# Hash-routed token block, then shared and top-two routed expert feed-forward layer

A Trainium2 kernel in Tile, and a series of changes to it. Each change is traced through the code, then its result is given.

`run` opens `tc.manual_schedule` over five engines, so each engine takes its instructions in written order, and tracked accesses to tiles and DRAM tensors place the waits between them. `hash_plan` sorts the tokens into 19 blocks of 128. `attention` pipelines those blocks through normalisation and two products of split float32r operands, and GpSimd scatters the rows into `x1d` and `x2d`. `mlp` then walks 92 slots: 11 shared weight chunks over the first 1024 rows, 24 routed chunks, and the 11 shared chunks over the other 1024 rows. Each slot runs one `up_unit`, while `load_chunk` and `step` bring in and split weights two chunks ahead, `more_logits` advances the router logits, and `fills` holds the routing, gather and combine work due in that slot.

## The inputs

The reference program's inputs, by name, type and shape:

~~~text
x: float32 [4, 512, 512]
itok_BxS_13_99985: int32 [4, 512]
ctx_2048: float32 [4, 512, 512]
L0_ffn_router: float32 [512, 8]
L0_ffn_w_up_gate: float32 [8, 512, 704]
L0_ffn_w_down: float32 [8, 352, 512]
L0_ffn_shared_w_up_gate: float32 [512, 2816]
L0_ffn_shared_w_down: float32 [1408, 512]
~~~

## The kernel

This version passes the check below.

~~~python
from collections import defaultdict
from contextlib import ExitStack
import numpy as np
import concourse.bass as bass
import concourse.tile as tile
from concourse import mybir
from concourse.masks import make_identity
F32 = mybir.dt.float32
FR = mybir.dt.float32r
F16 = mybir.dt.float16
I32 = mybir.dt.int32
AF = mybir.ActivationFunctionType
ALU = mybir.AluOpType
AX = mybir.AxisListType
PSUM = bass.MemoryType.PSUM
DRAM = bass.MemoryType.DRAM
T, D = 2048, 512
NT = T // 128
KD = D // 128
NH = 4
NX = (T + NH * 127) // 128
VE = 25000 // NH
EPS = 1e-5
PAST = 4096.0
NE, CAP = 8, 640
TE = CAP // 128
NSL = NE * TE
NSC = 11
GROUP = 3
RW = D + 4
NV = 5
VS = 4
VD = 2
LSTART = 1
PLAN = 14
def split(nc, hi, lo, src):
    nc.scalar.copy(hi, src)
    nc.vector.tensor_tensor(lo, src, hi.bitcast(F32), ALU.subtract)
def mm3(nc, out, a, b, start, stop):
    ah, al = a
    bh, bl = b
    nc.tensor.matmul(out=out, lhsT=al, rhs=bh, start=start, stop=False)
    nc.tensor.matmul(out=out, lhsT=ah, rhs=bl, start=False, stop=False)
    nc.tensor.matmul(out=out, lhsT=ah, rhs=bh, start=False, stop=stop)
def rows_at(idx):
    return bass.IndirectOffsetOnAxis(ap=idx, axis=0)
class Kernel:
    def __init__(self, tc):
        self.tc, self.nc = tc, tc.nc
    def consts(self, pool):
        nc = self.nc
        iota_i = pool.tile([128, 128], I32, name="iota_i")
        nc.gpsimd.iota(iota_i, [[1, 128]], base=0, channel_multiplier=0)
        part_i = pool.tile([128, 1], I32, name="part_i")
        nc.gpsimd.iota(part_i, [[1, 1]], base=0, channel_multiplier=1)
        tok_i = pool.tile([128, NT], I32, name="tok_i")
        nc.gpsimd.iota(tok_i, [[128, NT]], base=1, channel_multiplier=1)
        self.ones = pool.tile([128, 128], F16, name="ones")
        nc.gpsimd.memset(self.ones, 1.0)
        self.zero = pool.tile([128, NE * NT], F32, name="zero")
        nc.gpsimd.memset(self.zero, 0.0)
        self.mark = pool.tile([1, 1], F32, name="mark")
        self.mhalf = pool.tile([128, 1], F32, name="mhalf")
        nc.gpsimd.memset(self.mhalf, -0.5)
        self.ident = pool.tile([128, 128], F32, name="ident")
        make_identity(nc, self.ident)
        self.iota = pool.tile([128, 128], F16, name="iota")
        nc.vector.tensor_copy(self.iota, iota_i)
        part = pool.tile([128, 1], F32, name="part")
        nc.vector.tensor_copy(part, part_i)
        self.tok1 = pool.tile([128, NT], F32, name="tok1")
        nc.vector.tensor_copy(self.tok1, tok_i)
        self.tri = pool.tile([128, 128], F16, name="tri")
        nc.vector.tensor_scalar(self.tri, self.iota, part, None, ALU.is_gt)
    def gather(self, out, src, idx):
        self.nc.gpsimd.indirect_dma_start(out=out, out_offset=None, in_=src, in_offset=rows_at(idx))
    def scatter(self, dst, idx, src, key, limit=None):
        kw = {} if limit is None else dict(bounds_check=limit, oob_is_err=False)
        self.nc.gpsimd.memset(self.mark, 0.0)
        i = self.nc.gpsimd.indirect_dma_start(out=dst, out_offset=rows_at(idx), in_=src, in_offset=None, **kw).ins
        self.tc.declare_no_dep(i, group=key, reason="rows of a permutation")
        self.tc.add_to_no_dep_group(key, i)
    def halves(self, p, pos, s):
        V = self.nc.vector
        out = []
        for k, (op, v) in enumerate(((ALU.bitwise_and, 127), (ALU.logical_shift_right, 7))):
            i = p.tile([128, NT], I32, name=f"hvi{k}{s}")
            V.tensor_scalar(i, pos, v, None, op)
            f = p.tile([128, NT], F16, name=f"hvf{k}{s}")
            V.tensor_copy(f, i)
            out.append(f)
        return out
    def one_hots(self, big, lo, hi, vals, w):
        V, n, io = self.nc.vector, len(vals), self.iota
        c = NT * 128
        a = big[:, 0:c].rearrange("p (j m) -> p j m", m=128)
        b0 = big[:, c : c + NT * w].rearrange("p (j m) -> p j m", m=w)
        c += NT * w
        b = big[:, c : c + NT * n * w].rearrange("p (j n m) -> p j n m", n=n, m=w)
        sh = [128, NT, w]
        V.tensor_tensor(
            b0, io[:, 0:w].unsqueeze(1).to_broadcast(sh), hi.unsqueeze(2).to_broadcast(sh), ALU.is_equal
        )
        for i, v in enumerate(vals):
            self.nc.gpsimd.tensor_tensor(b[:, :, i, :], b0, v.unsqueeze(2).to_broadcast(sh), ALU.mult)
        sh = [128, NT // 2, 128]
        for i in range(2):
            j = bass.ts(i, NT // 2)
            V.tensor_tensor(
                a[:, j, :], io.unsqueeze(1).to_broadcast(sh), lo[:, j].unsqueeze(2).to_broadcast(sh), ALU.is_equal
            )
        return a, b
    def invert(self, tab, ab, first, last):
        a, b = ab
        for j in range(NT):
            self.nc.tensor.matmul(
                out=tab, lhsT=a[:, j, :], rhs=b[:, j], start=first and j == 0, stop=last and j == NT - 1
            )
    def transpose(self, src):
        t = self.ps["tp"].tile([128, KD, 128], F32, name="tps", tag="tp")
        for k in range(KD):
            self.nc.tensor.transpose(t[:, k, :], src[:, bass.ts(k, 128)], self.ident)
        return t
    def hash_plan(self, p, keep, big, ti):
        nc, V, zero = self.nc, self.nc.vector, self.zero
        ge = p.tile([128, NH + 1, NT], F32, name="ge")
        nc.gpsimd.memset(ge[:, 0, :], 1.0)
        nc.gpsimd.memset(ge[:, NH, :], 0.0)
        for e in range(1, NH):
            V.tensor_scalar(ge[:, e, :], ti, float(VE * e), None, ALU.is_ge)
        sh = [128, NH, NT]
        oh = p.tile(sh, F32, name="oh")
        V.tensor_tensor(oh, ge[:, 0:NH, :], ge[:, 1 : NH + 1, :], ALU.subtract)
        cp = p.tile([128, NH], F32, name="cp")
        V.tensor_reduce(cp, oh, AX.X, ALU.add)
        cph = p.tile([128, NH], F16, name="cph")
        V.tensor_copy(cph, cp)
        pp = self.ps["mm"].tile([128, 2, NH], F32, name="pp", tag="mm")
        nc.tensor.matmul(out=pp[:, 0, :], lhsT=self.tri, rhs=cph, start=True, stop=True)
        nc.tensor.matmul(out=pp[:, 1, :], lhsT=self.ones, rhs=cph, start=True, stop=True)
        run = p.tile(sh, F32, name="run")
        V.tensor_tensor_scan(
            run.rearrange("p e j -> p (e j)"), oh.rearrange("p e j -> p (e j)"),
            zero[:, 0 : NH * NT], 0.0, ALU.add, ALU.add,
        )
        own = p.tile([128, NH], F32, name="own")
        V.tensor_tensor(own, cp, run[:, :, NT - 1], ALU.subtract)
        ro = p.tile(sh, F32, name="ro")
        V.tensor_tensor(ro, run, oh, ALU.subtract)
        nt = p.tile([128, NH], I32, name="nt")
        V.tensor_scalar(nt, pp[:, 1, :], 127.0, None, ALU.add)
        nti = p.tile([128, NH], I32, name="nti")
        V.tensor_scalar(nti, nt, 7, None, ALU.logical_shift_right)
        ntf = p.tile([128, NH], F32, name="ntf")
        V.tensor_copy(ntf, nti)
        en = p.tile([128, NH], F32, name="en")
        V.tensor_tensor_scan(en, ntf, zero[:, 0:NH], 0.0, ALU.add, ALU.add)
        st = p.tile([128, NH], F32, name="st")
        V.tensor_tensor(st, en, ntf, ALU.subtract)
        b1 = p.tile([128, NH], F32, name="b1")
        V.tensor_tensor(b1, own, pp[:, 0, :], ALU.add)
        b2 = p.tile([128, NH], F32, name="b2")
        V.scalar_tensor_tensor(b2, st, 128.0, b1, ALU.mult, ALU.add)
        def place(b, name):
            s = p.tile(sh, F32, name=name + "s")
            V.tensor_tensor(s, ro, b.unsqueeze(2).to_broadcast(sh), ALU.add)
            m = p.tile(sh, F32, name=name + "m")
            V.tensor_tensor(m, s, oh, ALU.mult)
            f = self.const.tile([128, NT], F32, name=name)
            V.tensor_reduce(f, m.rearrange("p e j -> p j e"), AX.X, ALU.add)
            return f
        posf = place(b2, "pos")
        pos = p.tile([128, NT], I32, name="posi")
        V.tensor_copy(pos, posf)
        lo, hi = self.halves(p, pos, "x")
        ec = p.tile([128, NH], F32, name="ec")
        V.tensor_tensor_scan(ec, pp[:, 1, :], zero[:, 0:NH], 1.0, ALU.add, ALU.add)
        es = p.tile([128, NH], F32, name="es")
        V.tensor_tensor(es, ec, pp[:, 1, :], ALU.subtract)
        b3 = p.tile([128, NH], F32, name="b3")
        V.tensor_tensor(b3, es, b1, ALU.add)
        self.rank1 = place(b3, "rank1")
        tab = self.ps["mm"].tile([128, 2, NX], F32, name="tab", tag="mm")
        ab = self.one_hots(big, lo, hi, (self.tok1, self.rank1), NX)
        self.invert(tab, ab, True, True)
        self.tokf = keep.tile([128, NX], F32, name="tokf")
        V.tensor_scalar(self.tokf, tab[:, 0, :], -1.0, 0.0, ALU.add, ALU.max)
        self.gidx = keep.tile([128, NX], I32, name="gidx")
        V.tensor_copy(self.gidx, self.tokf)
        yield
        pad = p.tile([128, NX], F32, name="pad")
        V.tensor_scalar(pad, tab[:, 1, :], 0.0, PAST, ALU.is_equal, ALU.mult)
        self.sidx = keep.tile([128, NX], I32, name="sidx")
        V.scalar_tensor_tensor(self.sidx, tab[:, 1, :], -1.0, pad, ALU.add, ALU.add)
        ex = p.tile([1, NX], F32, name="ex1")
        V.tensor_scalar(ex, self.iota[0:1, 0:NX], st[0:1, 1:2], None, ALU.is_ge)
        for e in range(2, NH):
            e2 = p.tile([1, NX], F32, name=f"ex{e}")
            V.scalar_tensor_tensor(e2, self.iota[0:1, 0:NX], st[0:1, e : e + 1], ex, ALU.is_ge, ALU.add)
            ex = e2
        self.ei = keep.tile([1, NX], I32, name="ei")
        V.tensor_copy(self.ei, ex)
        yield
    def norm_stats(self, pool, src):
        nc = self.nc
        st = pool.tile([128, 6], F32, name="st")
        nc.vector.bn_stats(st, src)
        mv = pool.tile([128, 2], F32, name="mv")
        nc.vector.bn_aggr(mv, st)
        ve = pool.tile([128, 1], F32, name="ve")
        nc.vector.tensor_scalar(ve, mv[:, 1:2], EPS, None, ALU.add)
        rs = pool.tile([128, 1], F32, name="rs")
        nc.gpsimd.tensor_tensor(rs, ve, self.mhalf, ALU.pow)
        return mv, rs
    def norm_apply(self, out, src, stats):
        mv, rs = stats
        self.nc.vector.tensor_scalar(out, src, mv[:, 0:1], rs, ALU.subtract, ALU.mult)
    def attention(self, x, tok, ctx, each):
        nc, tc, ps = self.nc, self.tc, self.ps
        with ExitStack() as es:
            def pool(name, bufs):
                return es.enter_context(tc.tile_pool(name=name, bufs=bufs))
            keep, wp = pool("keep", 1), pool("w", 1)
            xp5, xp2, sp, tp, tp1 = pool("xp5", 5), pool("xp2", 2), pool("sp", 4), pool("tp", 2), pool("tp1", 1)
            v = [dict() for _ in range(NX)]
            def ok(f):
                return lambda j, *a: f(j, *a) if 0 <= j < NX else None
            @ok
            def load(j):
                v[j]["x"] = xp5.tile([128, D], F32, name="xt")
                self.gather(v[j]["x"], x, self.gidx[:, j : j + 1])
            @ok
            def stats1(j):
                v[j]["s1"] = self.norm_stats(sp, v[j]["x"])
            @ok
            def apply1(j):
                v[j]["n"] = xp2.tile([128, D], F32, name="xn")
                self.norm_apply(v[j]["n"], v[j]["x"], v[j]["s1"])
            @ok
            def turn(j, src):
                v[j][src + "P"] = self.transpose(v[j][src])
            @ok
            def parts(j, src):
                h = tp.tile([128, KD, 128], FR, name=src + "h")
                l = tp.tile([128, KD, 128], FR, name=src + "l")
                split(nc, h, l, v[j][src + "P"])
                v[j][src + "T"] = (h, l)
            def product(j, src, pool):
                h, l = v[j][src + "T"]
                e = v[j]["e"]
                o = ps[pool].tile([128, D], F32, name="o", tag=pool)
                for k in range(KD):
                    r = (wks[k][:, 0, bass.ds(e, 1), :], wks[k][:, 1, bass.ds(e, 1), :])
                    mm3(nc, o, (h[:, k, :], l[:, k, :]), r, k == 0, k == KD - 1)
                return o
            @ok
            def up(j):
                v[j]["e"] = nc.tensor.value_load(self.ei[0:1, j : j + 1], min_val=0, max_val=NH - 1)
                v[j]["u"] = product(j, "n", "mm")
            @ok
            def gate(j):
                g = tp1.tile([128, D], F32, name="g")
                nc.scalar.activation(g, v[j]["u"], AF.Silu)
                v[j]["h"] = tp1.tile([128, D], F32, name="h")
                nc.vector.tensor_tensor(v[j]["h"], g, v[j]["u"], ALU.mult)
            @ok
            def down(j):
                y = product(j, "h", "out")
                v[j]["x1"] = xp2.tile([128, D], F32, name="x1")
                nc.vector.tensor_tensor(v[j]["x1"], v[j]["x"], y, ALU.add)
            @ok
            def stats2(j):
                v[j]["s2"] = self.norm_stats(sp, v[j]["x1"])
            @ok
            def apply2(j):
                x2 = xp2.tile([128, RW], F32, name="x2")
                nc.scalar.copy(x2[:, D:RW], self.tokf[:, j : j + 1].to_broadcast([128, RW - D]))
                self.norm_apply(x2[:, 0:D], v[j]["x1"], v[j]["s2"])
                self.scatter(self.x2d, self.sidx[:, j : j + 1], x2, "x2d", T - 1)
            @ok
            def store1(j):
                self.scatter(self.x1d, self.sidx[:, j : j + 1], v[j]["x1"], "x1d", T - 1)
            ti = keep.tile([128, NT], I32, name="ti")
            nc.sync.dma_start(out=ti, in_=tok)
            wks, wst = [], []
            for k in range(KD):
                if k % 2 == 0:
                    s = self.xT.tile([128, 2, NH, D], F32, name="wst", tag="xT")
                wst.append(s[:, k % 2])
                wks.append(wp.tile([128, 2, NH, D], FR, name=f"wk{k}"))
                nc.sync.dma_start(out=wst[k], in_=ctx[k])
            def cut_hi(k):
                for e in range(0, NH, 2):
                    nc.scalar.copy(wks[k][:, 0, e : e + 2], wst[k][:, e : e + 2])
            def cut_lo(eng, k, e, n=1):
                c = slice(e, e + n)
                eng.tensor_tensor(wks[k][:, 1, c], wst[k][:, c], wks[k][:, 0, c].bitcast(F32), ALU.subtract)
            V, P = nc.vector, nc.gpsimd
            with tc.tile_pool(name="plan", bufs=1) as p:
                for k in range(KD):
                    cut_hi(k)
                big = self.upw.tile([128, NT * (128 + 3 * NX)], F16, name="big", tag="up")
                plan = self.hash_plan(p, keep, big, ti)
                next(plan)
                for j in range(4):
                    load(j)
                cut_lo(V, 0, 0, 2)
                next(plan)
                cut_lo(V, 0, 2, 2)
                stats1(0)
                cut_lo(P, 3, 0)
                cut_lo(V, 1, 0, 2)
                apply1(0)
                turn(0, "n")
                cut_lo(V, 1, 2, 2)
                parts(0, "n")
                cut_lo(P, 3, 1)
                cut_lo(V, 2, 0, 2)
                cut_lo(V, 2, 2, 2)
                cut_lo(V, 3, 2, 2)
                stats1(1)
                apply1(1)
            for j in range(NX + 2):
                parts(j - 1, "h")
                up(j)
                stats2(j - 2)
                stats1(j + 2)
                gate(j)
                apply2(j - 2)
                turn(j + 1, "n")
                parts(j + 1, "n")
                apply1(j + 2)
                store1(j - 2)
                load(j + 4)
                down(j - 1)
                turn(j, "h")
                each(j)
    def load_chunk(self):
        nc = self.nc
        i = len(self.weights)
        if i == len(self.chunks):
            return
        src, wid = self.chunks[i]
        n = KD * 2 * wid
        w = self.stage.tile([128, n + D], F32, name="wc", tag="stage")
        nc.sync.dma_start(out=w, in_=src)
        up = self.upw.tile([128, 2, n], FR, name="wu", tag="up")
        dn = self.dnw.tile([128, 2, D], FR, name="wd", tag="dn")
        m = n // 2
        self.steps += [
            lambda: split(nc, dn[:, 0], dn[:, 1], w[:, n : n + D]),
            lambda: split(nc, up[:, 0, 0:m], up[:, 1, 0:m], w[:, 0:m]),
            lambda: split(nc, up[:, 0, m:n], up[:, 1, m:n], w[:, m:n]),
        ]
        self.weights.append((up.rearrange("p s (k m) -> p s k m", k=KD), dn, wid))
    def step(self, n=1):
        for _ in range(min(n, len(self.steps))):
            self.steps.pop(0)()
    def up_unit(self, w, xs, between):
        nc = self.nc
        up, _, wid = w
        n = xs.shape[3]
        gu = []
        for s in range(2):
            o = self.ps["mm"].tile([wid, n], F32, name="gu", tag="mm")
            for k in range(KD):
                c = bass.ds(s * wid, wid)
                mm3(nc, o, (up[:, 0, k, c], up[:, 1, k, c]), (xs[:, 0, k, :], xs[:, 1, k, :]), k == 0, k == KD - 1)
            gu.append(o)
        g = self.tmp.tile([wid, n], F32, name="g", tag="g")
        nc.scalar.activation(g, gu[0], AF.Silu)
        h = self.tmp.tile([wid, n], F32, name="hf", tag="h")
        nc.vector.tensor_tensor(h, g, gu[1], ALU.mult)
        between()
        hs = self.hp.tile([wid, 2, n], FR, name="hs", tag="hs")
        split(nc, hs[:, 0], hs[:, 1], h)
        return hs
    def down_tile(self, ws, hs, t):
        o = self.ps["out"].tile([128, D], F32, name="dout", tag="out")
        c = bass.ts(t, 128)
        for i, (w, h) in enumerate(zip(ws, hs)):
            d = w[1][0 : w[2]]
            mm3(self.nc, o, (h[:, 0, c], h[:, 1, c]), (d[:, 0], d[:, 1]), i == 0, i == len(ws) - 1)
        return o
    def new_row(self):
        return self.row.tile([128, RW], F32, name="row", tag="row")
    def x2_row(self, j):
        r = self.new_row()
        self.nc.sync.dma_start(out=r, in_=self.x2d[bass.ts(j, 128), :])
        return r
    def x_block(self, n, pool=None):
        return (pool or self.xT).tile([128, 2, KD, n], FR, name="xs", tag="xT")
    def fill(self, xs, t, r):
        c = bass.ts(t, 128)
        split(self.nc, xs[:, 0, :, c], xs[:, 1, :, c], self.transpose(r))
    def logits(self):
        nc = self.nc
        rows = {i: self.x2_row(i) for i in range(2)}
        sums, puts = [], []
        for j in range(NT):
            if j + 2 < NT:
                rows[j + 2] = self.x2_row(j + 2)
            r = rows.pop(j)
            lt = self.ltp.tile([128, NE], F32, name="lt")
            nc.scalar.copy(self.tokc[:, j : j + 1], r[:, D : D + 1])
            for e in range(NV):
                scr = self.tmp.tile([128, D], F32, name="scr", tag="scr0")
                nc.vector.tensor_tensor_reduce(
                    scr, r[:, 0:D], self.rt[:, e, :], 1.0, 0.0, ALU.mult, ALU.add, lt[:, e : e + 1]
                )
                if NV + e < NE:
                    scr = self.tmp.tile([128, D], F32, name="scr", tag="scr1", bufs=2)
                    nc.gpsimd.tensor_tensor(scr, r[:, 0:D], self.rt[:, NV + e, :], ALU.mult)
                    for s, o in sums:
                        nc.scalar.activation(s, s, AF.Identity, accum_out=o)
                    sums = [(scr, lt[:, NV + e : NV + e + 1])]
                if e == 1 and puts:
                    self.scatter(self.lgd, *puts.pop())
                yield
            puts.append((self.tokc[:, j : j + 1], lt, "lgd"))
        for s, o in sums:
            nc.scalar.activation(s, s, AF.Identity, accum_out=o)
        self.scatter(self.lgd, *puts.pop())
    def route_plan(self, p, keep):
        S = [128, NT, NE]
        nc, V, tc = self.nc, self.nc.vector, self.tc
        def new(name, shape=S, dt=F32):
            return p.tile(shape, dt, name=name, tag=name)
        def wide(a):
            return a.unsqueeze(2).to_broadcast(S)
        lg = new("lg")
        nc.sync.dma_start(out=lg, in_=self.lgd.rearrange("(j p) e -> p j e", p=128))
        w8i = new("w8i", [128, NE], I32)
        nc.gpsimd.iota(w8i, [[-1, NE]], base=NE, channel_multiplier=0)
        yield
        w8 = new("w8", [128, NE])
        V.tensor_copy(w8, w8i)
        w8b = w8.unsqueeze(1).to_broadcast(S)
        ohs, tops = [], []
        cur = lg
        for k in range(2):
            m = new(f"m{k}", [128, NT])
            V.tensor_reduce(m, cur, AX.X, ALU.max)
            eq = new("eq")
            V.tensor_tensor(eq, cur, wide(m), ALU.is_equal)
            ca = new("ca")
            V.tensor_tensor(ca, eq, w8b, ALU.mult)
            s = new(f"s{k}", [128, NT])
            V.tensor_reduce(s, ca, AX.X, ALU.max)
            oh = new(f"oh{k}")
            V.tensor_tensor(oh, w8b, wide(s), ALU.is_equal)
            if k == 0:
                nx = new("nx")
                V.scalar_tensor_tensor(nx, oh, -3.0e38, cur, ALU.mult, ALU.add)
                cur = nx
            ohs.append(oh)
            tops.append((m, s))
        dl = new("dl", [128, NT])
        V.tensor_tensor(dl, tops[1][0], tops[0][0], ALU.subtract)
        oh = new("oh", [128, NE, NT], F16)
        V.tensor_tensor(oh.rearrange("p e j -> p j e"), ohs[0], ohs[1], ALU.add)
        yield
        q = self.ps["tp"].tile([128, 2, NE, NT], F32, name="q", tag="tp")
        nc.tensor.matmul(out=q[:, 0], lhsT=self.tri, rhs=oh, start=True, stop=True)
        nc.tensor.matmul(out=q[:, 1], lhsT=self.ones, rhs=oh, start=True, stop=True)
        ex = new("ex", [128, NT])
        nc.scalar.activation(ex, dl, AF.Exp)
        den = new("den", [128, NT])
        V.tensor_scalar(den, ex, 1.0, None, ALU.add)
        cw = [new("cw0", [128, NT]), new("cw1", [128, NT])]
        V.reciprocal(cw[0], den)
        V.tensor_tensor(cw[1], ex, cw[0], ALU.mult)
        tot = new("tot", [128, NE, NT])
        V.tensor_copy(tot, q[:, 1])
        run = new("run", [128, NE, NT])
        V.tensor_tensor_scan(
            run.rearrange("p e j -> p (e j)"), tot.rearrange("p e j -> p (e j)"), self.zero, 0.0, ALU.add, ALU.add
        )
        off = new("off", [128, NE])
        V.tensor_tensor(off[:, 0:1], run[:, 0, 0:1], run[:, 0, 0:1], ALU.subtract)
        V.tensor_copy(off[:, 1:NE], run[:, 0 : NE - 1, NT - 1])
        pe = new("pe", [128, NE, NT])
        V.tensor_tensor(pe, run, tot, ALU.subtract)
        pf = new("pf", [128, NE, NT])
        V.tensor_tensor(pf, pe, off.unsqueeze(2).to_broadcast([128, NE, NT]), ALU.subtract)
        pg = new("pg", [128, NE, NT])
        V.tensor_tensor(pg, pf, q[:, 0], ALU.add)
        pej = pg.rearrange("p e j -> p j e")
        ct = new("ct", [128, NT, 4])
        abs_ = []
        for k in range(2):
            yield
            pp = new("pp")
            V.tensor_tensor(pp, ohs[k], pej, ALU.mult)
            pos = new("pos", [128, NT])
            V.tensor_reduce(pos, pp, AX.X, ALU.add)
            ok = new("ok", [128, NT])
            V.tensor_scalar(ok, pos, float(CAP), None, ALU.is_lt)
            eb = new("eb", [128, NT])
            V.tensor_scalar(eb, tops[k][1], -float(CAP), float(CAP * NE), ALU.mult, ALU.add)
            sf = new("sf", [128, NT])
            V.scalar_tensor_tensor(sf, pos, float(CAP - 1), eb, ALU.min, ALU.add)
            ci = new(f"ci{k}", [128, NT], I32)
            V.tensor_copy(ci, sf)
            V.tensor_copy(ct[:, :, k], sf)
            V.tensor_tensor(ct[:, :, 2 + k], cw[k], ok, ALU.mult)
            tv = new("tv", [128, NT])
            V.tensor_tensor(tv, self.rank1, ok, ALU.mult)
            lo, hi = self.halves(p, ci, f"r{k}")
            n = NT * (128 + 2 * NSL)
            abs_.append(self.one_hots(self.big[:, k * n : (k + 1) * n], lo, hi, (tv,), NSL))
        nc.sync.dma_start(out=self.ctd.rearrange("(j p) e -> p j e", p=128), in_=ct)
        yield
        tab = self.ps["tp"].tile([128, NSL], F32, name="tab", tag="tp")
        for k in range(2):
            self.invert(tab, abs_[k], k == 0, k == 1)
        self.ridx = keep.tile([128, NSL], I32, name="ridx")
        V.tensor_scalar(self.ridx, tab, -1.0, 0.0, ALU.add, ALU.max)
    def mlp(self, first_x, router, out):
        nc, tc = self.nc, self.tc
        with ExitStack() as es:
            def pool(name, bufs):
                return es.enter_context(tc.tile_pool(name=name, bufs=bufs))
            keep = pool("keep2", 1)
            xr = pool("xr", 2)
            acp = pool("acc", 8)
            self.hp, self.tmp, yrow, self.ltp = pool("hp", 8), pool("tmp", 1), pool("yrow", 2), pool("ltp", 3)
            rpl = pool("rpl", 1)
            acc = {}
            fills = defaultdict(list)
            self.tokc = keep.tile([128, NT], I32, name="tokc")
            self.rt = xr.tile([128, NE, D], F32, name="rt", tag="xr")
            nc.sync.dma_start(out=self.rt, in_=router.partition_broadcast(128))
            def shared_done(s):
                def f(t, o, first, last):
                    j = 8 * s + t
                    if first:
                        acc[j] = acp.tile([128, D], F32, name="acc", tag="acc")
                        nc.sync.dma_start(out=acc[j], in_=self.x1d[bass.ts(j, 128), :])
                    nc.vector.tensor_tensor(acc[j], acc[j], o, ALU.add)
                    if last and s == 0:
                        nc.sync.dma_start(out=self.accd[bass.ts(j, 128), :], in_=acc[j])
                    elif last:
                        self.scatter(out, self.tokc[:, j : j + 1], acc[j], "out")
                return f
            def routed_done(e):
                def f(t, o, first, last):
                    y = yrow.tile([128, D], F32, name="y")
                    nc.scalar.copy(y, o)
                    nc.sync.dma_start(out=self.ybuf[bass.ts(e * TE + t, 128), :], in_=y)
                return f
            ctc = keep.tile([128, NT, 4], F32, name="ctc")
            cti = keep.tile([128, NT, 2], I32, name="cti")
            def combine(j):
                a = acc.get(j) if j >= 8 else None
                if a is None:
                    a = self.new_row()[:, 0:D]
                    nc.sync.dma_start(out=a, in_=self.accd[bass.ts(j, 128), :])
                gs = []
                for k in range(2):
                    g = self.new_row()[:, 0:D]
                    self.gather(g, self.ybuf, cti[:, j, k : k + 1])
                    gs.append(g)
                def finish():
                    for k in range(2):
                        nc.vector.scalar_tensor_tensor(a, gs[k], ctc[:, j, 2 + k : 3 + k], a, ALU.mult, ALU.add)
                    if j < 8:
                        self.scatter(out, self.tokc[:, j : j + 1], a, "out")
                return finish
            groups = []
            for s in range(2):
                for i in range(0, NSC, GROUP):
                    n = min(GROUP, NSC - i)
                    groups.append(dict(x=("s", s), n=n, nt=(4, 4), done=shared_done(s), first=i == 0, last=i + n == NSC))
                for e in range(NE if s == 0 else 0):
                    groups.append(dict(x=("r", e), n=3, nt=(3, 2), done=routed_done(e), first=True, last=True))
            def downs(g):
                t0 = 0
                for b, n in enumerate(g["nt"]):
                    for t in range(n):
                        g["done"](t0 + t, self.down_tile(g["ws"], g["hs"][b], t), g["first"], g["last"])
                        more_logits(VD)
                    t0 += n
            S0, R = 2 * NSC, 6
            S1 = S0 + R * NE
            st = {}
            lgs = self.logits()
            def more_logits(n):
                for _ in range(n):
                    next(lgs, None)
            def plan_step():
                if "plan" not in st:
                    st["plan"] = self.route_plan(rpl, keep)
                next(st["plan"], None)
            def take_big():
                self.big = xr.tile([128, 2 * NT * (128 + 2 * NSL)], F16, name="big", tag="xr")
            fills[PLAN + 1].append(take_big)
            for s in range(PLAN, PLAN + 6):
                fills[s].append(plan_step)
            nxt = {("s", 0): first_x}
            def routed_x(e, s):
                xs = xr.tile([128, 2, KD, CAP], FR, name="xr", tag="xr")
                nxt["r", e] = [xs[:, :, :, 0:384], xs[:, :, :, 384:CAP]]
                rows = {}
                def load(t):
                    rows[t] = self.new_row()
                    self.gather(rows[t], self.x2d, self.ridx[:, e * TE + t : e * TE + t + 1])
                for i in range(TE):
                    fills[s[i]].append(lambda t=i: load(t))
                    fills[s[TE + i]].append(lambda t=i: self.fill(xs, t, rows[t]))
            def shared_x(s):
                xs = [None, None]
                nxt["s", 1] = xs
                rows = {}
                def load(t):
                    rows[t] = self.x2_row(8 + t)
                def fill(t):
                    if t % 4 == 0:
                        xs[t // 4] = self.x_block(512)
                    self.fill(xs[t // 4], t % 4, rows[t])
                for i in range(8):
                    fills[s[i]].append(lambda t=i: load(t))
                    fills[s[8 + i]].append(lambda t=i: fill(t))
            def start_routed(e, s):
                return lambda: routed_x(e, s)
            a = S0
            fills[PLAN + 5].append(start_routed(0, [PLAN + 5] * 4 + [21] * 6))
            for e in range(1, NE):
                a = S0 + R * (e - 1)
                fills[a].append(start_routed(e, [a + i for i in (0, 0, 1, 1, 2, 2, 3, 3, 4, 4)]))
            a = S1 - R
            fills[a].append(lambda a=a: shared_x([a + i for i in (0, 0, 1, 2, 2, 3, 3, 4, 1, 2, 2, 3, 3, 4, 4, 5)]))
            def table(j):
                self.gather(ctc[:, j, :], self.ctd, self.tokc[:, j : j + 1])
            for j in range(NT):
                fills[S0 + 8 + 2 * j].append(lambda j=j: table(j))
            fills[S0 + 42].append(lambda: nc.vector.tensor_copy(cti, ctc[:, :, 0:2]))
            def combine_start(j):
                st["c", j] = combine(j)
            for j in range(NT):
                a = S1 + 3 + j
                fills[a].append(lambda j=j: combine_start(j))
                fills[a + 1].append(lambda j=j: st["c", j]())
            slot, wi, prev = 0, 0, None
            for gi, g in enumerate(groups):
                g["hs"], g["ws"] = [[], []], []
                for ci in range(g["n"]):
                    self.load_chunk()
                    w = self.weights[wi]
                    wi += 1
                    g["ws"].append(w)
                    for b in range(2):
                        g["hs"][b].append(self.up_unit(w, nxt[g["x"]][b], lambda: self.step()))
                        self.step(b)
                        if ci == 0 and b == 0 and prev is not None:
                            downs(prev)
                        if slot >= LSTART:
                            more_logits(VS)
                        i = 0
                        while i < len(fills[slot]):
                            fills[slot][i]()
                            i += 1
                        slot += 1
                prev = g
                if gi == 3:
                    downs(g)
                    prev = None
            downs(prev)
    def run(self, x, tok, ctx, router, wsh, wr2, wr1, out):
        nc, tc = self.nc, self.tc
        with ExitStack() as es:
            def pool(name, bufs, **kw):
                return es.enter_context(tc.tile_pool(name=name, bufs=bufs, **kw))
            self.ps = {n: pool("ps_" + n, b, space=PSUM) for n, b in (("mm", 4), ("tp", 2), ("out", 2))}
            dram = pool("dram", 1, space=DRAM)
            for n, sh in (
                ("x1d", [T, D]), ("x2d", [T, RW]), ("accd", [T // 2, D]), ("ybuf", [NE * CAP, D]),
                ("lgd", [T, NE]), ("ctd", [T, 4]),
            ):
                setattr(self, n, dram.tile(sh, F32, name=n))
            self.stage, self.upw, self.dnw = pool("stage", 2), pool("upw", 2), pool("dnw", 6)
            self.xT, self.row = pool("xT", 2), pool("row", 4)
            self.chunks = [(wsh[c], 128) for c in range(NSC)]
            for e in range(NE):
                self.chunks += [(wr2[e, 0], 128), (wr2[e, 1], 128), (wr1[e], 96)]
            self.chunks += self.chunks[:NSC]
            self.weights, self.steps = [], []
            E = mybir.EngineType
            es.enter_context(tc.manual_schedule(engines={E.PE, E.DVE, E.Activation, E.Pool, E.SP}))
            self.const = pool("const", 1)
            self.consts(self.const)
            first_x = [None, None]
            rows = {}
            def each(j):
                if j in (5, 9):
                    self.load_chunk()
                if 5 < j:
                    self.step()
                for t0, t1, j0 in ((0, 4, 10), (4, 8, 14)):
                    if j0 <= j < j0 + 4:
                        rows[t0 + j - j0] = self.x2_row(t0 + j - j0)
                    if j0 + 2 <= j < j0 + 6:
                        t = j - j0 - 2
                        if t == 0:
                            first_x[t0 // 4] = self.x_block(512)
                        self.fill(first_x[t0 // 4], t, rows[t0 + t])
            self.attention(x, tok, ctx, each)
            self.mlp(first_x, router, out)
def kernel(**inputs):
    import concourse.bacc as bacc
    from concourse.bass_utils import run_bass_kernel_spmd
    a = {k: np.ascontiguousarray(v) for k, v in inputs.items()}
    wu, wd = a["L0_ffn_w_up_gate"], a["L0_ffn_w_down"]
    su, sd = a["L0_ffn_shared_w_up_gate"], a["L0_ffn_shared_w_down"]
    inner, shared = wd.shape[1], sd.shape[0]
    def pack(up, down, half, c0, n):
        rows = up.reshape(KD, 128, -1)
        cols = np.concatenate([rows[:, :, c0 : c0 + n], rows[:, :, half + c0 : half + c0 + n]], axis=2)
        d = np.zeros((128, D), down.dtype)
        d[:n] = down[c0 : c0 + n]
        return np.concatenate([cols.transpose(1, 0, 2).reshape(128, -1), d], axis=1)
    arrays = {
        "x": a["x"].reshape(T, D),
        "tok": np.ascontiguousarray(a["itok_BxS_13_99985"].reshape(NT, 128).T),
        "ctx": np.ascontiguousarray(a["ctx_2048"].transpose(2, 0, 1).reshape(KD, 128, NH, D)),
        "router": np.ascontiguousarray(a["L0_ffn_router"].T),
        "wsh": np.stack([pack(su, sd, shared, 128 * c, 128) for c in range(NSC)]),
        "wr2": np.stack([np.stack([pack(wu[e], wd[e], inner, 128 * c, 128) for c in range(2)]) for e in range(NE)]),
        "wr1": np.stack([pack(wu[e], wd[e], inner, 256, 96) for e in range(NE)]),
    }
    nc = bacc.Bacc("TRN2", target_bir_lowering=False, num_devices=1)
    args = [
        nc.dram_tensor("in_" + k, v.shape, mybir.dt.from_np(v.dtype), kind="ExternalInput").ap()
        for k, v in arrays.items()
    ]
    args.append(nc.dram_tensor("out", (T, D), F32, kind="ExternalOutput").ap())
    with tile.TileContext(nc) as tc:
        Kernel(tc).run(*args)
    r = run_bass_kernel_spmd(nc, [{"in_" + k: v for k, v in arrays.items()}], core_ids=[0])
    return r.results[0]["out"].reshape(a["x"].shape)
~~~

## The check

Each version is built for the chip and then run in the instruction-level simulator with its race detector on. The run must end, and the outputs must be finite and agree with the reference within bounds. A version can fail by a data race (a PSUM bank conflict among them), a semaphore race, a deadlock, NaN or inf, wrong values, a read of memory that it has not written, or a refusal by the build. The simulator fills memory that was never written with NaN and refuses most reads of bytes that still belong to an earlier tile. Tile gives a tile its slot at its first write; tiles of one tag take their slots in the order in which the code first writes them, while other ready work may be reordered; a deadlock over slots is found when the kernel is built.

## Change 1, to the kernel above

~~~diff
--- before.py
+++ after.py
@@ -59,7 +59,6 @@
         nc.gpsimd.memset(self.ones, 1.0)
         self.zero = pool.tile([128, NE * NT], F32, name="zero")
         nc.gpsimd.memset(self.zero, 0.0)
-        self.mark = pool.tile([1, 1], F32, name="mark")
         self.mhalf = pool.tile([128, 1], F32, name="mhalf")
         nc.gpsimd.memset(self.mhalf, -0.5)
         self.ident = pool.tile([128, 128], F32, name="ident")
@@ -76,7 +75,6 @@
         self.nc.gpsimd.indirect_dma_start(out=out, out_offset=None, in_=src, in_offset=rows_at(idx))
     def scatter(self, dst, idx, src, key, limit=None):
         kw = {} if limit is None else dict(bounds_check=limit, oob_is_err=False)
-        self.nc.gpsimd.memset(self.mark, 0.0)
         i = self.nc.gpsimd.indirect_dma_start(out=dst, out_offset=rows_at(idx), in_=src, in_offset=None, **kw).ins
         self.tc.declare_no_dep(i, group=key, reason="rows of a permutation")
         self.tc.add_to_no_dep_group(key, i)
@@ -356,7 +354,7 @@
     def step(self, n=1):
         for _ in range(min(n, len(self.steps))):
             self.steps.pop(0)()
-    def up_unit(self, w, xs, between):
+    def up_unit(self, w, xs):
         nc = self.nc
         up, _, wid = w
         n = xs.shape[3]
@@ -371,7 +369,6 @@
         nc.scalar.activation(g, gu[0], AF.Silu)
         h = self.tmp.tile([wid, n], F32, name="hf", tag="h")
         nc.vector.tensor_tensor(h, g, gu[1], ALU.mult)
-        between()
         hs = self.hp.tile([wid, 2, n], FR, name="hs", tag="hs")
         split(nc, hs[:, 0], hs[:, 1], h)
         return hs
@@ -393,34 +390,19 @@
     def fill(self, xs, t, r):
         c = bass.ts(t, 128)
         split(self.nc, xs[:, 0, :, c], xs[:, 1, :, c], self.transpose(r))
-    def logits(self):
+    def logits(self, j, r):
         nc = self.nc
-        rows = {i: self.x2_row(i) for i in range(2)}
-        sums, puts = [], []
-        for j in range(NT):
-            if j + 2 < NT:
-                rows[j + 2] = self.x2_row(j + 2)
-            r = rows.pop(j)
-            lt = self.ltp.tile([128, NE], F32, name="lt")
-            nc.scalar.copy(self.tokc[:, j : j + 1], r[:, D : D + 1])
-            for e in range(NV):
-                scr = self.tmp.tile([128, D], F32, name="scr", tag="scr0")
-                nc.vector.tensor_tensor_reduce(
-                    scr, r[:, 0:D], self.rt[:, e, :], 1.0, 0.0, ALU.mult, ALU.add, lt[:, e : e + 1]
-                )
-                if NV + e < NE:
-                    scr = self.tmp.tile([128, D], F32, name="scr", tag="scr1", bufs=2)
-                    nc.gpsimd.tensor_tensor(scr, r[:, 0:D], self.rt[:, NV + e, :], ALU.mult)
-                    for s, o in sums:
-                        nc.scalar.activation(s, s, AF.Identity, accum_out=o)
-                    sums = [(scr, lt[:, NV + e : NV + e + 1])]
-                if e == 1 and puts:
-                    self.scatter(self.lgd, *puts.pop())
-                yield
-            puts.append((self.tokc[:, j : j + 1], lt, "lgd"))
-        for s, o in sums:
-            nc.scalar.activation(s, s, AF.Identity, accum_out=o)
-        self.scatter(self.lgd, *puts.pop())
+        lt = self.ltp.tile([128, NE], F32, name="lt")
+        nc.scalar.copy(self.tokc[:, j : j + 1], r[:, D : D + 1])
+        for e in range(NE):
+            scr = self.tmp.tile([128, D], F32, name="scr", tag=f"scr{e >= NV}", bufs=1 + (e >= NV))
+            o = lt[:, e : e + 1]
+            if e < NV:
+                nc.vector.tensor_tensor_reduce(scr, r[:, 0:D], self.rt[:, e, :], 1.0, 0.0, ALU.mult, ALU.add, o)
+            else:
+                nc.gpsimd.tensor_tensor(scr, r[:, 0:D], self.rt[:, e, :], ALU.mult)
+                nc.scalar.activation(scr, scr, AF.Identity, accum_out=o)
+        return lambda: self.scatter(self.lgd, self.tokc[:, j : j + 1], lt, "lgd")
     def route_plan(self, p, keep):
         S = [128, NT, NE]
         nc, V, tc = self.nc, self.nc.vector, self.tc
@@ -579,23 +561,30 @@
                 for b, n in enumerate(g["nt"]):
                     for t in range(n):
                         g["done"](t0 + t, self.down_tile(g["ws"], g["hs"][b], t), g["first"], g["last"])
-                        more_logits(VD)
                     t0 += n
             S0, R = 2 * NSC, 6
             S1 = S0 + R * NE
             st = {}
-            lgs = self.logits()
-            def more_logits(n):
-                for _ in range(n):
-                    next(lgs, None)
+            order = [0, 1, 2, 3, 4, 5, 6, 6, 7, 8, 9, 10, 11, 12, 12, 13]
+            def logit_row(i):
+                st["row", i] = self.x2_row(i)
+            def logit(i):
+                st["put", i] = self.logits(i, st["row", i])
             def plan_step():
                 if "plan" not in st:
                     st["plan"] = self.route_plan(rpl, keep)
                 next(st["plan"], None)
+            logit_row(0)
+            logit_row(1)
+            for i, s in enumerate(order):
+                fills[s].append(lambda i=i: logit(i))
+                if i + 2 < NT:
+                    fills[s].append(lambda i=i: logit_row(i + 2))
+                fills[s + 1].append(lambda i=i: st["put", i]())
             def take_big():
                 self.big = xr.tile([128, 2 * NT * (128 + 2 * NSL)], F16, name="big", tag="xr")
-            fills[PLAN + 1].append(take_big)
-            for s in range(PLAN, PLAN + 6):
+            fills[15].append(take_big)
+            for s in range(14, 20):
                 fills[s].append(plan_step)
             nxt = {("s", 0): first_x}
             def routed_x(e, s):
@@ -624,7 +613,7 @@
             def start_routed(e, s):
                 return lambda: routed_x(e, s)
             a = S0
-            fills[PLAN + 5].append(start_routed(0, [PLAN + 5] * 4 + [21] * 6))
+            fills[19].append(start_routed(0, [19, 20, 20, 20, 20, 21, 21, 21, 21, 21]))
             for e in range(1, NE):
                 a = S0 + R * (e - 1)
                 fills[a].append(start_routed(e, [a + i for i in (0, 0, 1, 1, 2, 2, 3, 3, 4, 4)]))
@@ -650,12 +639,10 @@
                     wi += 1
                     g["ws"].append(w)
                     for b in range(2):
-                        g["hs"][b].append(self.up_unit(w, nxt[g["x"]][b], lambda: self.step()))
-                        self.step(b)
+                        g["hs"][b].append(self.up_unit(w, nxt[g["x"]][b]))
+                        self.step(1 + b)
                         if ci == 0 and b == 0 and prev is not None:
                             downs(prev)
-                        if slot >= LSTART:
-                            more_logits(VS)
                         i = 0
                         while i < len(fills[slot]):
                             fills[slot][i]()
~~~

The change removes the `mark` memset and the `between` hook, moves `step` after `up_unit`, and turns `logits` from a generator into per-row calls at listed slots. Two things are to be checked: whether the five `row` tiles that `routed_x` gathers for expert 0 can pass through four slots given where `fill` is called, and whether every `lgd` scatter precedes `route_plan`'s load of `lg`.

`start_routed(0, [19, 20, 20, 20, 20, 21, 21, 21, 21, 21])` puts gather 0 in slot 19, gathers 1 to 4 in slot 20 and all five fills in slot 21. The previous reader of a `row` tile is `logit(15)` in slot 13, so tiles 0 to 3 find four free slots. Gather 4 waits on GpSimd for tile 0, whose readers are the four transposes of `fill(0)`. Between the two stand only slot 21's `up_unit` and `step`, on PE, scalar and vector engines, and of the five gathers `fill(0)` needs gather 0 alone. Its `xr` tile takes the slot of `rt`, last read in slot 13. The PE therefore reaches `fill(0)`, and gather 4 gets its slot.

`order` lists sixteen rows, the last in slot 13, each with its put one slot later. The put of row 15 was appended to `fills[14]` before `plan_step`, so all sixteen scatters precede the load of `lg`, which waits for them.

`step(1 + b)` runs 1 + 2 splits per chunk, the three that `load_chunk` queues, so every chunk is split before its use. Both `up` splits come after the last `up_unit` of the chunk whose slot they take.

Verdict: it passes the check.

Result: the version passed the check.

## Change 2, on top of change 1

~~~diff
--- before.py
+++ after.py
@@ -73,11 +73,9 @@
         nc.vector.tensor_scalar(self.tri, self.iota, part, None, ALU.is_gt)
     def gather(self, out, src, idx):
         self.nc.gpsimd.indirect_dma_start(out=out, out_offset=None, in_=src, in_offset=rows_at(idx))
-    def scatter(self, dst, idx, src, key, limit=None):
+    def scatter(self, dst, idx, src, limit=None):
         kw = {} if limit is None else dict(bounds_check=limit, oob_is_err=False)
-        i = self.nc.gpsimd.indirect_dma_start(out=dst, out_offset=rows_at(idx), in_=src, in_offset=None, **kw).ins
-        self.tc.declare_no_dep(i, group=key, reason="rows of a permutation")
-        self.tc.add_to_no_dep_group(key, i)
+        self.nc.gpsimd.indirect_dma_start(out=dst, out_offset=rows_at(idx), in_=src, in_offset=None, **kw)
     def halves(self, p, pos, s):
         V = self.nc.vector
         out = []
@@ -274,10 +272,10 @@
                 x2 = xp2.tile([128, RW], F32, name="x2")
                 nc.scalar.copy(x2[:, D:RW], self.tokf[:, j : j + 1].to_broadcast([128, RW - D]))
                 self.norm_apply(x2[:, 0:D], v[j]["x1"], v[j]["s2"])
-                self.scatter(self.x2d, self.sidx[:, j : j + 1], x2, "x2d", T - 1)
+                self.scatter(self.x2d, self.sidx[:, j : j + 1], x2, T - 1)
             @ok
             def store1(j):
-                self.scatter(self.x1d, self.sidx[:, j : j + 1], v[j]["x1"], "x1d", T - 1)
+                self.scatter(self.x1d, self.sidx[:, j : j + 1], v[j]["x1"], T - 1)
             ti = keep.tile([128, NT], I32, name="ti")
             nc.sync.dma_start(out=ti, in_=tok)
             wks, wst = [], []
@@ -402,7 +400,7 @@
             else:
                 nc.gpsimd.tensor_tensor(scr, r[:, 0:D], self.rt[:, e, :], ALU.mult)
                 nc.scalar.activation(scr, scr, AF.Identity, accum_out=o)
-        return lambda: self.scatter(self.lgd, self.tokc[:, j : j + 1], lt, "lgd")
+        return lambda: self.scatter(self.lgd, self.tokc[:, j : j + 1], lt)
     def route_plan(self, p, keep):
         S = [128, NT, NE]
         nc, V, tc = self.nc, self.nc.vector, self.tc
@@ -523,7 +521,7 @@
                     if last and s == 0:
                         nc.sync.dma_start(out=self.accd[bass.ts(j, 128), :], in_=acc[j])
                     elif last:
-                        self.scatter(out, self.tokc[:, j : j + 1], acc[j], "out")
+                        self.scatter(out, self.tokc[:, j : j + 1], acc[j])
                 return f
             def routed_done(e):
                 def f(t, o, first, last):
@@ -547,7 +545,7 @@
                     for k in range(2):
                         nc.vector.scalar_tensor_tensor(a, gs[k], ctc[:, j, 2 + k : 3 + k], a, ALU.mult, ALU.add)
                     if j < 8:
-                        self.scatter(out, self.tokc[:, j : j + 1], a, "out")
+                        self.scatter(out, self.tokc[:, j : j + 1], a)
                 return finish
             groups = []
             for s in range(2):
~~~

The change drops the `key` argument from `scatter`, together with `declare_no_dep` and `add_to_no_dep_group`, so scatters into one tensor take the ordinary tracked dependencies. Two things are to be checked: whether the waits now placed between scatters and the reads of `x1d`, `x2d` and `lgd` form no cycle, and whether each `x2_row` load still follows the scatters that write its rows.

Every scatter is issued from GpSimd into DRAM, so it asks for no slot that another tile holds. It now also waits for the previous scatter into the same tensor. That one is already issued, and the Trainium skill's page on DMA states that semaphore waits happen on the issuing sequencer while the DMA engines only consume their queues, so the wait cannot stop it. The slot waits point the same way: `x1` and `x2` have two slots and wait for the scatter two blocks back, and `lt` has three and waits for the put three rows back. From iteration 11 on, a scatter into `x2d` also waits for the `x2_row` loads written before it, whose `row` slots come free by fills of earlier iterations. Loads of `x1d` and `lg` are written after the last scatter into `x1d` and `lgd`. Each of these waits points to earlier code, and no circle forms.

In `attention`, iteration 10 + t calls `x2_row(t)` after the scatter of block 8 + t. At most three experts pad ahead of a token, 127 slots each, 381 in all. A row of block t therefore lies in sorted block t + 3 or earlier, already scattered, and the load waits for it. Every later `x2_row` follows all 19 scatters.

Verdict: it passes the check.

Result: the version passed the check.

## Change 3, on top of change 2

~~~diff
--- before.py
+++ after.py
@@ -28,11 +28,7 @@
 NSC = 11
 GROUP = 3
 RW = D + 4
-NV = 5
-VS = 4
-VD = 2
-LSTART = 1
-PLAN = 14
+NV = 4
 def split(nc, hi, lo, src):
     nc.scalar.copy(hi, src)
     nc.vector.tensor_tensor(lo, src, hi.bitcast(F32), ALU.subtract)
~~~

The change lowers `NV` from 5 to 4, which moves one router column from the vector engine to GpSimd and ScalarE, and deletes four other module constants. Two things are to be checked: whether the GpSimd products and `accum_out` sums fill every `lt` column from `NV` up before its scatter, with two `scr` slots for that tag, and whether no remaining line names a deleted constant.

`logits` runs `e` from 0 to 7. For 0 to 3 the vector engine's `tensor_tensor_reduce` writes column `e` of `lt`, using the one slot of `scrFalse`. For 4 to 7 GpSimd multiplies into a `scrTrue` tile, and `nc.scalar.activation(scr, scr, AF.Identity, accum_out=o)` sums it into column `e`. Four and four make all eight columns.

`scrTrue` has two slots: product 6 waits for sum 4, product 7 for sum 5, and the next row's product 4 for sum 6. Each sum, and the product it reads, is written before the product that waits for it, so the waits run backwards through the code. The scatter is the returned lambda, called one slot later; it reads the whole of `lt` and so waits for all eight columns.

`VS`, `VD`, `LSTART` and `PLAN` served the `more_logits` calls and the old `fills` indices. The version it starts from has no `more_logits` and writes `fills[15]`, `range(14, 20)` and `fills[19]` as literals. Of the five only `NV` is still named, inside `logits`, so every name resolves.

Verdict: it passes the check.

Result: the version passed the check.

## Change 4, to the kernel above

~~~diff
--- before.py
+++ after.py
@@ -371,7 +371,6 @@
         nc.scalar.activation(g, gu[0], AF.Silu)
         h = self.tmp.tile([wid, n], F32, name="hf", tag="h")
         nc.vector.tensor_tensor(h, g, gu[1], ALU.mult)
-        between()
         hs = self.hp.tile([wid, 2, n], FR, name="hs", tag="hs")
         split(nc, hs[:, 0], hs[:, 1], h)
         return hs
~~~

The change deletes the `between()` call in `up_unit`, so the main loop of `mlp` advances `self.steps` only through `self.step(b)`. Two things are to be checked: whether the splits queued by `load_chunk` have written both halves of a chunk's `up` tile before `up_unit` multiplies by it, and whether its `dn` split has run before `down_tile` reads it.

Chunks 0 and 1 are split during `attention`. Iteration i of `mlp` loads chunk i + 2 and queues three splits, `dn` first; only `self.step(b)` remains, zero and then one, so one split runs per chunk. Iterations 0 to 2 serve chunk 2, iterations 3 to 5 serve chunk 3. Chunk 2's upper `up` half is split after both its `up_unit` calls, so unwritten bytes are read. The `dn` halves of chunks 0 to 2 are ready for the first `downs`, but chunk 4's comes after the second. Both faults need a run; the build fails before that.

In iteration 3 the `wc` tiles of chunks 3 and 4 hold both `stage` slots. Chunk 5's load on the sync queue waits for chunk 3's third split, in iteration 5. Behind that load stand the `acc` loads of `downs(prev)`. The first `acc` add on the vector engine waits for its load, so two `dout` tiles keep both `out` slots and the third blocks the PE. Chunk 3's splits stand behind that add on the vector queue. The circle is closed.

Verdict: it deadlocks.

Result: the version deadlocked.

~~~text
DeadlockException: Deadlock detected!
Tile wc_2475 (needed by I-2476, InstDMACopy from kernel.py::346) is waiting for a slot of tag 'stage' of pool 'stage' (bufs=2); all of that tag's slots are held by wc_2248, wc_2367.
Tile dout_2563 (needed by I-2564, InstMatmult from kernel.py::42) is waiting for a slot of tag 'out' of pool 'ps_out' (bufs=2); all of that tag's slots are held by dout_2512, dout_2543.
If the tiles on a line above must be live at the same time, raise bufs= for their tag or give some of them another tag.
  line 736, in kernel: with tile.TileContext(nc) as tc:
~~~
